# A change to a kernel

A Trainium2 kernel in raw Bass. Each change is traced through the code before it is run; then its result is given, and at the end why.

## The inputs

From the reference program:

~~~python
kernel_name = 'mk_xattn_seq_d1_seqx_r8_9db978'
~~~

The reference program's inputs, by name, type and shape:

~~~text
x: float32 [8, 56, 256]
ctx_2048: float32 [8, 1500, 256]
L0_xattn_ln1_scale: float32 [256]
L0_xattn_ln1_offset: float32 [256]
L0_xattn_wq1: float32 [256, 2048]
L0_xattn_bq1: float32 [2048]
L0_xattn_wk1: float32 [256, 2048]
L0_xattn_bk1: float32 [2048]
L0_xattn_wv1: float32 [256, 2048]
L0_xattn_bv1: float32 [2048]
L0_xattn_wo1: float32 [2048, 256]
L0_xattn_bo1: float32 [256]
L0_xattn_bias_k1: float32 [1, 1, 16, 128]
L0_xattn_bias_v1: float32 [1, 1, 16, 128]
L0_xattn_ln2_scale: float32 [256]
L0_xattn_ln2_offset: float32 [256]
L0_xattn_wq2: float32 [256, 2048]
L0_xattn_bq2: float32 [2048]
L0_xattn_wk2: float32 [256, 2048]
L0_xattn_bk2: float32 [2048]
L0_xattn_wv2: float32 [256, 2048]
L0_xattn_bv2: float32 [2048]
L0_xattn_wo2: float32 [2048, 256]
L0_xattn_bo2: float32 [256]
L0_xattn_bias_k2: float32 [1, 1, 16, 128]
L0_xattn_bias_v2: float32 [1, 1, 16, 128]
L0_xattn_ln_mlp_scale: float32 [256]
L0_xattn_ln_mlp_offset: float32 [256]
L0_xattn_w_fc1: float32 [256, 1024]
L0_xattn_b_fc1: float32 [1024]
L0_xattn_w_fc2: float32 [1024, 256]
L0_xattn_b_fc2: float32 [256]
~~~

## The kernel

This version passes the check below. Parts that the changes do not touch are left out, as marked.

~~~python
import concourse.bass as bass
from concourse import mybir
from contextlib import ExitStack
F32 = mybir.dt.float32
F32R = mybir.dt.float32r
ALU = mybir.AluOpType
ACT = mybir.ActivationFunctionType
X = mybir.AxisListType.X
ds = bass.ds
LAYERS, B, Q, D, H, K, T, F = 2, 8, 56, 256, 16, 128, 1500, 1024
P = 128
DC = D // P
ROWS = B * Q
RG = 4
RGP = ROWS // RG
# ... lines 16 to 25 left out
KEPT = (B - 1) * PIECES
BANK = 512
HALVES = 2
GT = (4, 3)
GROUPS = B * HALVES
STEPS = HALVES * NCT
LAYER_STEPS = B * STEPS
SUB_LAG, PV_LAG = 14, 17
# ... lines 34 to 39 stand in the diff
SPLIT_NEXT, SPLIT_SECOND = (12, 15), (0, 4)
QUARTER, QUARTERS = 32, 4
MOVES = QUARTERS * QUARTERS
TURNED = GROUPS - 1
TURN_STEP = 7
NAT_W = 2 * D + 2
FT = F // P
QUADS = H // 4
JOBS = 2 * H
SCALE = float(K) ** -0.5
LN_EPS = 1e-5
# ... lines 51 to 53 left out
COL_BQ = COL_LN + 3 * 2 * DC
COL_BV = COL_BQ + LAYERS * H
COL_B1 = COL_BV + LAYERS * H
N_COLS = COL_B1 + FT
INIT = 4
LN_CHAIN = 5
# ... lines 60 to 64 left out
def build(nc, x_rows, ctx_nat, ctx_tr, weights, cols, out_bias, head_rows, value_rows,
          ident_in, mask_in, pick_in, dk_rows, lb_flat, out):
    stack = ExitStack()
    with stack:
        place_at = [(nc.sbuf_base + 63) // 64 * 64]
        def sb(name, shape, dtype):
            size = 4
            for n in shape[1:]:
                size *= n
            at = place_at[0]
            place_at[0] += (size + 31) // 32 * 32
            return nc.alloc_sbuf_tensor_at(name, shape, dtype, offset=at)
        def sem(name):
            return stack.enter_context(nc.semaphore(name))
# ... lines 79 to 82 left out
        xres = sb("xres", [RGP, RG, D], F32)
        ident = sb("ident", [P, P], F32)
        filler = sb("filler", [P, P], F32)
        col = sb("col", [P, N_COLS], F32)
        bo = sb("bo", [RGP, D], F32)
        rden = sb("rden", [P, NT], F32)
        pn_extra = sb("pn_extra", [P, NT], F32)
        mx_part = sb("mx_part", [P, BLOCKS, GT[0] * BLOCKS], F32)
        mx_all = sb("mx_all", [P, GT[0] * BLOCKS], F32)
        g_cols = sb("g_cols", [P, DC, H], F32)
        cq = sb("cq", [H, LAYERS], F32)
        dv = sb("dv", [EXTRA, LAYERS, K], F32)
        mask = sb("mask", [EXTRA, H], F32)
        pick = sb("pick", [P, TQ, EXTRA], F32)
# ... lines 97 to 103 stand in the diff
        ln_r = sb("ln_r", [RGP, RG], F32)
        ln_b = sb("ln_b", [RGP, RG], F32)
        p80 = sb("p80", [EXTRA, ROWS], F32R)
        at_turn = place_at[0]
# ... lines 108 to 114 stand in the diff
        slots = [sb("slots0", [XT, NCT, GT[0] * P], F32)]
        at_slots1 = place_at[0]
        slots.append(sb("slots1", [XT, NCT, GT[1] * P], F32))
        at_qs = place_at[0]
        qs = [sb("qs0", [P, 2, DC, GT[0] * P], F32R)]
        at_qs1 = place_at[0]
        qs.append(sb("qs1", [P, 2, DC, GT[1] * P], F32R))
# ... lines 122 to 124 left out
        on = sb("on", [P, GT[0], D + 2], F32)
# ... lines 126 to 149 left out
        xn = sb("xn", [RGP, RG, D], F32)
# ... lines 151 to 156 left out
        hrow = sb("hrow", [H, 3, LAYERS, K], F32)
        vrow = sb("vrow", [EXTRA, 2, LAYERS, K], F32)
        hdiff = sb("hdiff", [H, LAYERS, K], F32)
        hprod = sb("hprod", [H, LAYERS, K], F32)
# ... lines 161 to 166 left out
        OT_LAST = bank[1]
        PICK_BANK, LB_BANK, IDLE_BANK = bank[2], bank[4], bank[1]
        LN_BANK = [bank[7], bank[2]]
        FIRST_BANKS = [bank[0], bank[1], bank[2], bank[3]]
        Q_BANK = [bank[0], bank[1], bank[3], bank[4]]
        QP_BANK = [[bank[5], bank[6]], [bank[7], bank[2]]]
        C_BANK = [bank[0], bank[1], bank[7], bank[2]]
# ... lines 174 to 180 stand in the diff
        nat_hi, nat_lo, tr_hi, tr_lo = sem("nat_hi"), sem("nat_lo"), sem("tr_hi"), sem("tr_lo")
        w_in = [sem(f"w_in{u}") for u in range(4)]
        w_hi, w_lo, w_used = sem("w_hi"), sem("w_lo"), sem("w_used")
        hrow_in, vrow_in = sem("hrow_in"), sem("vrow_in")
# ... lines 185 to 191 stand in the diff
        qp_mm, qp_out = sem("qp_mm"), sem("qp_out")
        lb_mm, lb_rows_ready, lb_written = sem("lb_mm"), sem("lb_rows_ready"), sem("lb_written")
        slot_row_in = [sem(f"slot_row_in{h}") for h in range(HALVES)]
        max_row_in = [sem(f"max_row_in{h}") for h in range(HALVES)]
        qs_hi, qs_lo = sem("qs_hi"), sem("qs_lo")
        first_qs_hi, first_qs_lo = sem("first_qs_hi"), sem("first_qs_lo")
        most_qs_hi = sem("most_qs_hi")
        s_mm, copied, max_done = sem("s_mm"), sem("copied"), sem("max_done")
# ... lines 200 to 202 left out
        sub_done, exp_hi, exp_done = sem("sub_done"), sem("exp_hi"), sem("exp_done")
        pt_lo, pv_mm = sem("pt_lo"), sem("pv_mm")
        rden_ready, pn_ready = sem("rden_ready"), sem("pn_ready")
        on_act, on_dve = sem("on_act"), sem("on_dve")
        ot_mm, ot_out, ot_last = sem("ot_mm"), sem("ot_out"), sem("ot_last")
        turned, moved = sem("turned"), sem("moved")
        pn_picked = sem("pn_picked")
        dv80_step, p80_hi, p80_lo = sem("dv80_step"), sem("p80_hi"), sem("p80_lo")
        dvm_ready, oth_early, oth_hi, oth_lo = sem("dvm_ready"), sem("oth_early"), sem("oth_hi"), sem("oth_lo")
        oth_used = sem("oth_used")
        c_mm, c_hi, c_lo, g32_ready = sem("c_mm"), sem("c_hi"), sem("c_lo"), sem("g32_ready")
# ... lines 214 to 231 stand in the diff
                eng.sem_inc(counter, INIT)
        qt_tiles = qt[:].rearrange("p n c r -> p c n r")
        def head_rows_of(h):
            return qt[:].rearrange("p n c (h e) -> p c n h e", h=H, e=TQ)[:, :, :, ds(h, 1)].rearrange(
                "p c n a e -> p c n (a e)")
        def of_tiles(ap):
            return ap.rearrange("p (n r) -> p n r", r=P)
# ... lines 239 to 282 left out
        def _(sp):
            def load_weight(job, u, products):
                sp.wait_ge(w_lo, INIT + job - 3)
                settle(sp)
                if products is not None:
                    sp.wait_ge(gp_ready, INIT + products)
                    settle(sp)
                sp.dma_start(w_raw[u][:], weights[ds(job, 1)].rearrange("a p n -> (a p) n")).then_inc(w_in[u], 16)
            def load_bias(m):
                sp.wait_ge(xb_ready, INIT + m * RG)
                sp.dma_start(bo[:], out_bias[m:m + 1, :].rearrange("a n -> (a n)").partition_broadcast(RGP)).then_inc(
                    bo_in, 16)
            def load_dk_first(m):
                sp.wait_ge(gp_used, INIT + m * H)
                sp.dma_start(dk_first[:], dk_rows[m:m + 1, 0:4 * K].rearrange(
                    "a n -> (a n)").partition_broadcast(P)).then_inc(dk_first_in, 16)
            def load_dk_rest(m, part):
                sp.dma_start(dk_rest[:, part * 4 * K:(part + 1) * 4 * K], dk_rows[
                    m:m + 1, (part + 1) * 4 * K:(part + 2) * 4 * K].rearrange("a n -> (a n)").partition_broadcast(P)).then_inc(
                    dk_rest_in, 16)
            def load_nat(batch, n, p):
                sp.wait_ge(nat_lo, INIT + n)
                settle(sp)
                sp.dma_start(nat_stage[:], ctx_nat[ds(batch, 1), ds(p, 1)].rearrange(
                    "a b t c d -> (a b t) c d")).then_inc(nat_in, 16)
            def load_tr(batch, n, p):
                sp.wait_ge(tr_lo, INIT + n)
                settle(sp)
                sp.dma_start(tr_stage[:], ctx_tr[ds(batch, 1), ds(p, 1)].rearrange(
                    "a b p c t -> (a b p) c t")).then_inc(tr_in, 16)
# ... lines 313 to 327 stand in the diff
                sp.wait_ge(c_mm, INIT + l * H)
                settle(sp)
                load_dk_rest(l, 0)
                if l == 0:
                    load_nat(0, 0, 0)
                    load_tr(0, 0, 0)
                for quad in range(QUADS - 1):
                    for u in range(4):
                        load_weight(l * JOBS + quad * 4 + (u + 4), u, l * H + quad * 4 + (u + 1))
# ... lines 337 to 347 left out
                def load_extra(b, h, first):
                    if not first:
                        sp.wait_ge(mt_turned, INIT + l * GROUPS + b * 2 + (h - 1))
                        settle(sp)
                    sp.dma_start(t_max[h][CT:XT, :], extra_row(b, h)).then_inc(max_row_in[h], 16)
                    if not first:
                        sp.wait_ge(pt_lo, INIT + l * LAYER_STEPS + b * STEPS + (h * NCT - STEPS + 1))
                        settle(sp)
                    sp.dma_start(slots[h][CT:XT, 0, :], extra_row(b, h)).then_inc(slot_row_in[h], 16)
                def move_context(b, h, quarters=range(QUARTERS)):
                    sp.wait_ge(turned, INIT + l * TURNED + b * 2 + (h + 1))
                    settle(sp)
# ... lines 360 to 402 left out
                if l == 0:
                    sp.dma_start(mask[:], mask_in).then_inc(consts_in, 16)
                    sp.dma_start(pick[:], pick_in).then_inc(consts_in, 16)
# ... lines 406 to 409 left out
                sp.wait_ge(pt_lo, INIT + l * LAYER_STEPS + (LAYER_STEPS - NCT))
                settle(sp)
                for u in range(4):
                    load_weight(l * JOBS + (H + u), u, l * H + (H - 3 + u))
                move_context(B - 1, 0)
                if l + 1 < LAYERS:
                    sp.wait_ge(moved, INIT + (l + 1) * (TURNED * MOVES * 16))
                    load_dk_first(l + 1)
                with sp.Fori(0, QUADS) as quad:
                    for u in range(4):
                        load_weight(l * JOBS + quad * 4 + (H + 4 + u), u, None)
            load_bias(LAYERS)
            for u in range(4):
                load_weight(LAYERS * JOBS + 4 + u, u, None)
# ... lines 424 to 428 left out
        def _(pool):
            def weight_lo(job, u):
                pool.wait_ge(w_hi, INIT + job + 1)
                settle(pool)
                nc.gpsimd.tensor_tensor(w[u][:, LO, :], w_raw[u][:], as_f32(w[u][:, HI, :]),
                                        ALU.subtract).then_inc(w_lo, 1)
            def nat_part_lo(n, p):
# ... lines 436 to 438 left out
                settle(pool)
                nc.gpsimd.tensor_tensor(lo_part, nat_stage[:], as_f32(hi_part), ALU.subtract).then_inc(nat_lo, 1)
            def tr_part_lo(n, p):
                hi_part, lo_part = piece_views(p)[2:]
                pool.wait_ge(tr_hi, INIT + n + 1)
                settle(pool)
                nc.gpsimd.tensor_tensor(lo_part, tr_stage[:], as_f32(hi_part), ALU.subtract).then_inc(tr_lo, 1)
            def split_q(b, h, half, n):
                src = qt_tiles[:, half, ds(b * TILES + h * GT[0], GT[h])]
                nc.gpsimd.tensor_copy(of_tiles(qs[h][:, HI, half]), src).then_inc(qs_hi, 1)
                pool.wait_ge(qs_hi, INIT + n + 1)
# ... lines 450 to 462 stand in the diff
            nc.gpsimd.memset(nat[96:P, 0, :], 0.0).then_inc(setup_step, 1)
            pool.wait_ge(setup_step, INIT + 2)
            settle(pool)
            nc.gpsimd.memset(nat[:, :, D:D + 2], 1.0).then_inc(setup_step, 1)
            pool.wait_ge(setup_step, INIT + 3)
            settle(pool)
# ... lines 469 to 475 stand in the diff
                weight_lo(u, u)
            pool.wait_ge(h_lo, INIT + DC)
            for u in range(2, 4):
                weight_lo(u, u)
            for l in range(LAYERS):
                with pool.Fori(0, QUADS - 1) as quad:
                    for u in range(4):
                        weight_lo(l * JOBS + quad * 4 + (u + 4), u)
# ... lines 484 to 490 left out
                def weights_lo(b, i, h, c):
                    pool.wait_ge(exp_done, INIT + l * LAYER_STEPS + b * STEPS + (i + 1))
                    settle(pool)
                    nc.gpsimd.tensor_tensor(split_weights(h, LO, c), logits(h, c),
                                            as_f32(split_weights(h, HI, c)), ALU.subtract).then_inc(pt_lo, 1)
                def batch_steps(b, first, last):
                    pieces = l * KEPT + b * PIECES
                    for k in range(STEPS):
# ... lines 499 to 501 left out
                        if k in SPLIT_SECOND:
                            half = SPLIT_SECOND.index(k)
                            if half == 0:
                                pool.wait_ge(s_mm, INIT + l * LAYER_STEPS + b * STEPS + 1)
                                settle(pool)
# ... lines 507 to 516 left out
                        for half in range(DC):
                            if k == SPLIT_NEXT[0 if first else half] and not last:
                                if half == 0:
                                    pool.wait_ge(s_mm, INIT + l * LAYER_STEPS + b * STEPS + NCT)
                                    settle(pool)
# ... lines 522 to 529 left out
                pool.wait_ge(pt_lo, INIT + (l + 1) * LAYER_STEPS)
                settle(pool)
                pool.wait_ge(dv_ready, INIT + 1)
                dv_l = dv[:, ds(l, 1), :].rearrange("p a k -> p (a k)")
                nc.gpsimd.tensor_copy(dv80[:], dv_l).then_inc(dv80_step, 1)
                pool.wait_ge(dv80_step, INIT + l * 2 + 1)
                settle(pool)
                nc.gpsimd.tensor_tensor(dv80[32:64], dv_l[32:64], as_f32(dv80[32:64]),
                                        ALU.subtract).then_inc(dv80_step, 1)
                pool.wait_ge(dv80_step, INIT + l * 2 + 2)
                def mask_values(h, u):
                    nc.gpsimd.tensor_tensor(dvm[u][:], as_f32(dv80[:]), mask[:, ds(h, 1)].to_broadcast([EXTRA, K]),
                                            ALU.mult).then_inc(dvm_ready, 1)
                pool.wait_ge(consts_in, 16 * N_CONSTS)
                weight_lo(l * JOBS + H, 0)
                for u in range(4):
                    mask_values(u, u)
                weight_lo(l * JOBS + (H + 1), 1)
                pool.wait_ge(oth_lo, INIT + l * H + 2)
                for u in range(2, 4):
                    weight_lo(l * JOBS + (H + u), u)
                with pool.Fori(0, QUADS - 1) as quad:
                    for u in range(4):
                        weight_lo(l * JOBS + quad * 4 + (H + 4 + u), u)
                        pool.wait_ge(c_mm, INIT + l * H + quad * 4 + (u + 1))
                        settle(pool)
# ... lines 556 to 562 stand in the diff
                    weight_lo((l + 1) * JOBS + u, u)
            for u in range(4):
                weight_lo(LAYERS * JOBS + 4 + u, u)
        @block.tensor
        def _(pe):
            mm = nc.tensor.matmul
            def keep_busy(n):
                for _ in range(n):
                    mm(IDLE_BANK[:, 0:P], filler[:], filler[:], start=True, stop=True)
            def norm_transposes(m):
                for g in range(RG):
                    pe.wait_ge(xn_act if g % 2 else xn_dve, INIT + m * (RG // 2) + g // 2 + 1)
                    settle(pe)
                    for c in range(DC):
                        last = nc.tensor.transpose(LN_BANK[c][:, g * RGP:(g + 1) * RGP],
                                                   xn[:, g, c * P:(c + 1) * P], ident[0:RGP, 0:RGP])
                        if g == RG - 1:
                            last.then_inc(xt_mm, 1)
            def first_blocks(m, job, banks, done):
# ... lines 582 to 584 left out
                pe.wait_ge(w_hi, INIT + job + 2)
                for c in range(DC):
                    pe.wait_ge(h_hi, INIT + m * DC + c + 1)
                    for u in range(2):
                        term(u, HI, HI, c)
                for u in range(2):
                    pe.wait_ge(w_lo, INIT + job + u + 1)
# ... lines 592 to 599 left out
            def residual(m):
                pe.wait_ge(xb_ready, INIT + m * RG + RG)
                for g in range(RG):
                    mm(Y_BANK[g][0:RGP, 0:D], ident[0:RGP, 0:RGP], xres[:, g, :], start=True, stop=False)
            def project(out_bank, u, job, moving, ready, more):
                pe.wait_ge(w_hi, INIT + job + 1)
                for a, m in TERMS:
                    if (a, m) == (LO, HI):
                        pe.wait_ge(w_lo, INIT + job + 1)
# ... lines 609 to 618 left out
            def carried_queries(u, n):
# ... lines 620 to 623 left out
                pe.wait_ge(qp_out, INIT + 2 * (n - 1))
                pe.wait_ge(q_hi, INIT + n + 1)
# ... lines 626 to 631 left out
            def score_chunk(h, c, k, first, first_of=None):
# ... lines 633 to 636 left out
                for half, a, m in terms:
                    if first_of is not None and (half, a) == (0, HI):
                        pe.wait_ge(first_qs_lo if m else first_qs_hi, INIT + first_of + 1)
# ... lines 640 to 650 left out
            def context_transposes(j0, j1, out_bank):
                n = j1 - j0
                for half in range(DC):
                    for j in range(j0, j1):
                        at = (half * n + (j - j0)) * P
                        last = nc.tensor.transpose(out_bank[:, at:at + P], on[:, j, half * P:(half + 1) * P], ident[:])
                last.then_inc(ot_mm, 1)
            def head_context(u, n, job, extra):
                s = u % 2
                pe.wait_ge(c_lo, INIT + n - 3)
                if extra:
                    project(C_BANK[u][:, 0:ROWS], u, job, lambda m, c: oth[s][:, m, c, :],
                            ((oth_hi, INIT + n + 1), (oth_lo, INIT + n + 1)), True).then_inc(oth_used, 1)
                    pe.wait_ge(dvm_ready, INIT + n + 1)
# ... lines 665 to 667 left out
            def first_contexts(n, job):
# ... lines 669 to 673 left out
                for u in range(2):
                    pe.wait_ge(dvm_ready, INIT + n + u + 1)
                    mm(C_BANK[u][:, 0:ROWS], dvm[u][:], p80[:], start=False, stop=True).then_inc(c_mm, 1)
            def row_group(u, g, first, last_head, terms=TERMS):
                rows = slice(g * RGP, (g + 1) * RGP)
                for a, m in terms:
                    last = mm(Y_BANK[g][0:RGP, 0:D], cs[u][:, a, rows], w[u][:, m, D:2 * D],
# ... lines 681 to 703 left out
            def output_quad(n, job, extra, first, last_quad):
                for u in range(4):
                    if not (last_quad and u >= 2):
                        head_context((u + 2) % 4, n + (u + 2), job + (u + 2), extra)
                        output_rows(u, n + u, first and u == 0 and not extra)
                if last_quad:
                    last_output_rows(n + 2)
# ... lines 711 to 717 stand in the diff
                def extra_logits():
                    pe.wait_ge(gp_used, INIT + (l + 1) * H)
                    settle(pe)
                    pe.wait_ge(q_lo, INIT + (l + 1) * H)
                    for c in range(DC):
                        last = mm(LB_BANK[0:H, 0:ROWS], g_cols[:, c, :], ht32[:, c, :],
                                  start=(c == 0), stop=(c == DC - 1))
                    last.then_inc(lb_mm, 1)
                def query_quad(quad, first_quad, last_quad):
                    for u in range(4):
                        ahead = u + 2 if first_quad and u == 0 else u + 1
                        if not (last_quad and u == 3) and not (first_quad and u == 1):
                            queries(ahead % 4, l * H + quad * 4 + ahead, l * JOBS + quad * 4 + ahead)
                        carried_queries(u, l * H + quad * 4 + u)
                first_blocks(l, l * JOBS, Q_BANK, q_mm)
                pe.wait_ge(saved, INIT + l * RG)
# ... lines 734 to 738 left out
                def group_contexts(b, i, h, c, out_banks, tail_exp):
                    if h == 0 and c % PCT == 0:
                        pe.wait_ge(nat_lo, INIT + l * KEPT + b * PIECES + (i // STEPS) * PIECES + c // PCT + 1)
                    order = (3, 0, 1, 2) if h == 0 else range(GT[h])
                    if tail_exp is not None:
                        pe.wait_ge(exp_hi, INIT + l * SUB_LAG + tail_exp + 1)
                    else:
                        pe.wait_ge(pt_lo, INIT + l * LAYER_STEPS + b * STEPS + (i + 1))
                    for j in order:
                        if c == 0 and j == 3:
                            pe.wait_ge(on_dve, INIT + l * (3 * B) + b * 3 + (i // STEPS) * 3 - 1)
                        elif c == 0 and out_banks is O_LAST and j < 2:
                            pe.wait_ge(copied, INIT + (l + 1) * LAYER_STEPS)
                        elif c == 0 and out_banks is O_LAST:
                            pe.wait_ge(on_act, INIT + (l + 1) * (2 * GROUPS) - 3)
                        elif c == 0 and j in (0, 2):
                            pe.wait_ge(on_act, INIT + l * (2 * GROUPS) + b * 4 + (i // NCT) * 2 + j // 2 - 1)
# ... lines 756 to 760 left out
                    if tail_exp is not None:
                        pe.wait_ge(pt_lo, INIT + l * LAYER_STEPS + b * STEPS + (i + 1))
# ... lines 763 to 765 left out
                def batch_steps(b, first, tail):
                    for k in range(PV_LAG if tail else STEPS):
# ... lines 768 to 770 left out
                        if not tail:
                            banks = len(FIRST_BANKS) if first and k < FIRST_WIDE else len(S_BANK)
                            if not (first and k < banks):
                                pe.wait_ge(copied, INIT + l * LAYER_STEPS + b * STEPS + (k + 1 - banks))
                            if c == 0 and not (first and h == 0):
                                pe.wait_ge(qs_lo, INIT + l * (2 * GROUPS - 2) + b * 4 + 2 * h)
                            if h == 0 and c % PCT == 0:
                                pe.wait_ge(tr_lo, INIT + l * KEPT + b * PIECES + c // PCT + 1)
# ... lines 779 to 788 left out
                pe.wait_ge(on_act, INIT + (l + 1) * (2 * GROUPS) - 2)
                pe.wait_ge(on_dve, INIT + (l + 1) * (3 * B) - 1)
                residual(l)
                pe.wait_ge(on_act, INIT + (l + 1) * (2 * GROUPS) - 1)
                pe.wait_ge(on_dve, INIT + (l + 1) * (3 * B))
                context_transposes(0, 2, OT_BANK)
                pe.wait_ge(on_act, INIT + (l + 1) * (2 * GROUPS))
                context_transposes(2, GT[1], OT_LAST)
                pe.wait_ge(consts_in, 16 * N_CONSTS)
                pe.wait_ge(pn_ready, INIT + (l + 1) * GROUPS)
                settle(pe)
# ... lines 800 to 803 left out
                heads, jobs = l * H, l * JOBS + H
# ... lines 805 to 812 left out
            pe.wait_ge(c_lo, INIT + LAYERS * H - 2)
            first_blocks(LAYERS, LAYERS * JOBS, C_BANK, c_mm)
            output_quad(LAYERS * H, LAYERS * JOBS, False, True, False)
            output_quad(LAYERS * H + 4, LAYERS * JOBS + 4, False, False, True)
        @block.scalar
        def _(act):
            go = nc.scalar.activation
            def weight_hi(job, u, n_raw):
# ... lines 821 to 826 stand in the diff
                    go(xn[:, g, :], Y_BANK[g][0:RGP, 0:D] if m else xres[:, g, :], ACT.Identity,
                       bias=ln_b[:, g:g + 1], scale=ln_r[:, g:g + 1]).then_inc(xn_act, 1)
            def norm(m):
                at = m * (2 * DC) + COL_LN
                act.wait_ge(xt_mm, INIT + m * DC + DC)
                go(ht[:, HI, 0, :], LN_BANK[0][:, 0:ROWS], ACT.Identity, bias=col[:, ds(at + DC, 1)],
                   scale=col[:, ds(at, 1)]).then_inc(h_hi, 1)
                act.wait_ge(h32_ready, INIT + m * DC + 1)
# ... lines 835 to 851 stand in the diff
                def query_hi(u, h):
                    act.wait_ge(q_mm, INIT + l * H + h + 1)
                    go(qh[u][:, HI, :], Q_BANK[u][:, 0:ROWS], ACT.Identity,
                       bias=col[:, ds(l * H + h + COL_BQ, 1)]).then_inc(q_hi, 1)
                def query_quad(quad, last_quad):
                    for u in range(4):
                        h = quad * 4 + u
                        if not (last_quad and u == 3):
                            query_hi((u + 1) % 4, quad * 4 + (u + 1))
                        if u == 0:
                            weight_hi(l * JOBS + quad * 4 + 3, 3, l * 8 + quad)
                        elif not last_quad:
                            weight_hi(l * JOBS + quad * 4 + (u + 3), u - 1, l * 8 + quad + 1)
                        if last_quad and u == 3:
                            act.wait_ge(qp_out, INIT + l * (2 * H) + 2 * (H - 1))
                            act.wait_ge(gp_used, INIT + (l + 1) * H)
                            for half in range(DC):
                                go(most_heads(qs[0][:, HI, half]), qt_tiles[:, half, first_at:first_at + GT[0], 0:LAST_HEAD],
                                   ACT.Copy).then_inc(most_qs_hi, 1)
                        act.wait_ge(qp_mm, INIT + l * H + h + 1)
                        for c in range(DC):
                            if c == 1:
# ... lines 874 to 879 stand in the diff
                query_quad(QUADS - 1, True)
                act.wait_ge(qp_out, INIT + (l + 1) * (2 * H))
                go(last_head(qs[0][:, HI]), qt_tiles[:, :, first_at:first_at + GT[0], LAST_HEAD:P], ACT.Copy).then_inc(first_qs_hi, 1)
                def weights_hi(b, i, h, c, tail=False):
                    act.wait_ge(sub_done, INIT + l * LAYER_STEPS + b * STEPS + (i + 1))
                    act.wait_ge(pv_mm, INIT + l * LAYER_STEPS + b * STEPS + (i + 1 - RING))
                    rounded = go(split_weights(h, HI, c), logits(h, c), ACT.Exp)
                    if tail:
                        rounded.then_inc(exp_hi, 1)
                    go(logits(h, c), logits(h, c), ACT.Exp).then_inc(exp_done, 1)
                def normalized(b, h, out_banks):
                    act.wait_ge(rden_ready, INIT + l * GROUPS + b * 2 + (h + 1))
                    act.wait_ge(turned, INIT + l * TURNED + b * 2 + h)
                    for j in range(0, GT[h], 2):
                        go(on[:, j], out_banks[j][:, 0:D + 2], ACT.Copy,
                           scale=rden[:, ds(batch_at(l, b) * TILES + (h * GT[0] + j), 1)]).then_inc(on_act, 1)
                def copy_first(n):
# ... lines 897 to 902 left out
                        act.wait_ge(s_mm, INIT + l * LAYER_STEPS + (n + 1))
                    go(slot(h, c), scores(h, n, True), ACT.Copy).then_inc(copied, 1)
                def batch_steps(b, first, tail):
                    for k in range(PV_LAG if tail else STEPS):
                        h, c = divmod(k, NCT)
                        group = l * GROUPS + b * 2 + h
                        if c == 5 and not first:
# ... lines 910 to 915 stand in the diff
                            for n in early:
                                if n < STEPS:
                                    copy_first(n)
                        if (i >= 0 or not first) and not (tail and i >= 0) and not (first and k >= FIRST_WIDE):
                            weights_hi(b, i, ph, pc, tail)
                        if not first and not tail:
                            if c == 0:
# ... lines 923 to 925 left out
                            go(slot(h, c), scores(h, k), ACT.Copy).then_inc(copied, 1)
                        if tail and k == 11:
                            weight_hi(l * JOBS + H, 0, l * 8 + 4)
# ... lines 929 to 934 left out
                for s in range(2):
                    go(by_tile(oth[s][:, HI])[:, :, early], head_rows_of(s)[:, :, early],
                       ACT.Copy).then_inc(oth_early, 1)
                for u in range(1, 4):
                    weight_hi(l * JOBS + (H + u), u, l * 8 + 4)
# ... lines 940 to 942 left out
                go(qt_tiles[:, :, last_at - GT[1]:last_at - 1],
                   OT_BANK[:, 0:DC * 2 * P].rearrange("p (c n r) -> p c n r", c=DC, r=P), ACT.Copy).then_inc(ot_out, 1)
                act.wait_ge(ot_out, INIT + l + 1)
                act.wait_ge(ot_last, INIT + l + 1)
                act.wait_ge(moved, INIT + (l + 1) * (TURNED * MOVES * 16))
                for s in range(2):
                    go(by_tile(oth[s][:, HI])[:, :, late], head_rows_of(s)[:, :, late],
                       ACT.Copy).then_inc(oth_hi, 1)
                act.wait_ge(pn_picked, INIT + l + 1)
                go(p80[:].rearrange("p (t e) -> p t e", e=TQ), PICK_BANK[0:EXTRA, 0:ROWS].rearrange(
                    "p (e t) -> p t e", e=TQ), ACT.Copy).then_inc(p80_hi, 1)
                def context_hi(h, s, free):
                    act.wait_ge(oth_used, INIT + free)
                    go(by_tile(oth[s][:, HI]), head_rows_of(h), ACT.Copy).then_inc(oth_hi, 1)
                def head_context(u, h):
                    act.wait_ge(c_mm, INIT + l * H + h + 1)
                    go(cs[u][:, HI, :], C_BANK[u][:, 0:ROWS], ACT.Identity,
                       bias=col[:, ds(l * H + h + COL_BV, 1)]).then_inc(c_hi, 1)
                for u in range(2):
                    context_hi(u + 2, u, l * H + (u + 1))
                    head_context(u, u)
                def output_quad(quad, first_quad, last_quad):
                    for u in range(4):
                        if first_quad and u == 0:
                            weight_hi(l * JOBS + (H + 4), 0, l * 8 + 5)
                        if not (last_quad and u >= 2):
# ... lines 969 to 981 stand in the diff
                    go(xres[:, g, :], Y_BANK[g][0:RGP, 0:D], ACT.Copy).then_inc(saved, 1)
            def gelu(f):
                n = LAYERS * H + f
                act.wait_ge(c_mm, INIT + n + 1)
                act.wait_ge(c_lo, INIT + n - 1)
                go(g32[f % 2][:], C_BANK[f % 4][:, 0:ROWS], ACT.Gelu,
                   bias=col[:, COL_B1 + f:COL_B1 + f + 1]).then_inc(g32_ready, 1)
                act.wait_ge(g32_ready, INIT + f + 1)
                go(cs[f % 4][:, HI, :], g32[f % 2][:], ACT.Copy).then_inc(c_hi, 1)
            for f in range(FT):
                gelu(f)
                if 2 <= f < 6:
                    weight_hi(LAYERS * JOBS + (f + 2), f - 2, LAYERS * 8 + 1)
        @block.vector
        def _(dve):
            V = nc.vector
            def rows_of(m, g):
                return Y_BANK[g][0:RGP, 0:D] if m else xres[:, g, :]
            def statistics(m, g):
                V.bn_stats(ln_stat[:, g, :], rows_of(m, g)).then_inc(ln_stats, 1)
            def aggregate(m, g):
                dve.wait_ge(ln_stats, INIT + m * RG + g + 1)
                V.bn_aggr(ln_mv[:, g, :], ln_stat[:, g, :]).then_inc(ln_aggr, 1)
            def norm(m, while_waiting):
# ... lines 1006 to 1013 stand in the diff
                dve.wait_ge(ln_chain, INIT + base + 3)
                V.scalar_tensor_tensor(ln_r[:], ln_u[:], 1.5, ln_y[:], ALU.add, ALU.mult).then_inc(ln_chain, 1)
                dve.wait_ge(ln_chain, INIT + base + 4)
                V.scalar_tensor_tensor(ln_b[:], ln_mv[:, :, 0], -1.0, ln_r[:], ALU.mult, ALU.mult).then_inc(ln_chain, 1)
# ... lines 1018 to 1025 stand in the diff
                        dve.wait_ge(h_hi, INIT + m * DC + 1)
                    at = m * (2 * DC) + (COL_LN + c)
                    V.tensor_scalar(ht32[:, c, :], LN_BANK[c][:, 0:ROWS], col[:, ds(at, 1)], col[:, ds(at + DC, 1)],
                                    ALU.mult, ALU.add).then_inc(h32_ready, 1)
                dve.wait_ge(h32_ready, INIT + m * DC + DC)
                for c in range(DC):
                    dve.wait_ge(h_hi, INIT + m * DC + c + 1)
                    V.tensor_tensor(ht[:, LO, c, :], ht32[:, c, :], as_f32(ht[:, HI, c, :]),
                                    ALU.subtract).then_inc(h_lo, 1)
            def add_bias(m):
                dve.wait_ge(bo_in, m * 16 + 16)
                dve.wait_ge(saved, INIT + m * RG)
# ... lines 1038 to 1059 left out
            def output_sum():
                dve.wait_ge(xb_ready, INIT + LAYERS * RG + RG)
                for g in range(RG):
                    rows_complete(LAYERS, LAYERS * JOBS + FT, g)
                    V.tensor_tensor(xres[:, g, :], Y_BANK[g][0:RGP, 0:D], xres[:, g, :], ALU.add).then_inc(x_ready, 1)
# ... lines 1065 to 1073 left out
            def bias_differences():
                dve.wait_ge(hrow_in, 16)
                V.tensor_tensor(hdiff[:], hrow[:, 0], hrow[:, 1], ALU.subtract).then_inc(dk_ready, 1)
                dve.wait_ge(dk_ready, INIT + 1)
                V.tensor_tensor(hprod[:], hdiff[:], hrow[:, 2], ALU.mult).then_inc(cq_step, 1)
# ... lines 1079 to 1083 left out
            V.memset(filler[:], 0.0).then_inc(filled, 1)
# ... lines 1085 to 1089 left out
            norm(0, bias_differences)
            value_difference()
            for l in range(LAYERS):
                first_at = batch_at(l, 0) * TILES
                def query_lo(u, h):
                    dve.wait_ge(q_hi, INIT + l * H + h + 1)
                    V.scalar_tensor_tensor(qh[u][:, LO, :], Q_BANK[u][:, 0:ROWS], col[:, ds(l * H + h + COL_BQ, 1)],
                                           as_f32(qh[u][:, HI, :]), ALU.add, ALU.subtract).then_inc(q_lo, 1)
                def query_quad(quad, first_quad, last_quad):
                    for u in range(4):
                        h = quad * 4 + u
                        if not (last_quad and u == 3) and not (first_quad and u == 0):
                            query_lo((u + 1) % 4, quad * 4 + (u + 1))
                        if u == 2 and not last_quad:
                            dve.wait_ge(dk_rest_in, quad * 16 + (l * (QUADS - 1) + 1) * 16)
                        if not (first_quad and u < 2) and not (last_quad and u >= 2):
# ... lines 1106 to 1120 left out
                for half in range(DC):
                    dve.wait_ge(most_qs_hi, INIT + l * DC + half + 1)
                    V.tensor_tensor(most_heads(qs[0][:, LO, half]), qt_tiles[:, half, first_at:first_at + GT[0], 0:LAST_HEAD],
                                    most_heads(as_f32(qs[0][:, HI, half])), ALU.subtract)
                dve.wait_ge(first_qs_hi, INIT + l + 1)
# ... lines 1126 to 1134 left out
                def shifted(b, i, h, c):
                    if c == 0:
                        dve.wait_ge(copied, INIT + l * LAYER_STEPS + b * STEPS + (i + NCT))
# ... lines 1138 to 1140 left out
                def chunk_max(b, k, h, c, first):
                    done = (l * GROUPS + b * 2 + h) * (NCT - 1)
                    from_copy = first and k != NCT - 1
                    if from_copy:
                        dve.wait_ge(copied, INIT + l * LAYER_STEPS + (k + 1))
                    else:
                        dve.wait_ge(s_mm, INIT + l * LAYER_STEPS + b * STEPS + (k + 1))
                    if c == 1:
                        dve.wait_ge(copied, INIT + l * LAYER_STEPS + b * STEPS + k)
# ... lines 1150 to 1196 left out
                def extra_weights(b, h):
                    dve.wait_ge(on_act, INIT + l * (2 * GROUPS) + b * 4 + (2 * h + 2))
# ... lines 1199 to 1250 left out
                dve.wait_ge(consts_in, 16 * N_CONSTS)
# ... lines 1252 to 1266 left out
                def head_context(u, h):
                    dve.wait_ge(c_hi, INIT + l * H + h + 1)
                    V.scalar_tensor_tensor(cs[u][:, LO, :], C_BANK[u][:, 0:ROWS], col[:, ds(l * H + h + COL_BV, 1)],
# ... lines 1270 to 1279 left out
                def output_quad(quad, last_quad):
                    for u in range(4):
                        if last_quad and l + 1 < LAYERS and u < 3:
# ... lines 1283 to 1285 left out
                        if not (last_quad and u >= 2):
                            head_context((u + 2) % 4, quad * 4 + (u + 2))
                        if not last_quad:
# ... lines 1289 to 1292 left out
                output_statistics(l + 1, (l + 1) * JOBS)
                norm(l + 1, fourth_product if l + 1 < LAYERS else lambda: None)
            for f in range(FT):
                dve.wait_ge(c_hi, INIT + LAYERS * H + f + 1)
                V.tensor_tensor(cs[f % 4][:, LO, :], g32[f % 2][:], as_f32(cs[f % 4][:, HI, :]),
                                ALU.subtract).then_inc(c_lo, 1)
                if f == 1:
                    add_bias(LAYERS)
            output_sum()
def kernel(**inputs):
# ... lines 1303 to 1318 left out
    cols = np.concatenate([*norms, both("bq").reshape(-1, P), both("bv").reshape(-1, P),
                           a["b_fc1"].reshape(FT, P)]).T
    bias_k, bias_v = both("bias_k").reshape(LAYERS, H, K), both("bias_v").reshape(LAYERS, H, K)
    bk, bv, bq = (both(n).reshape(LAYERS, H, K) for n in ("bk", "bv", "bq"))
# ... lines 1323 to 1330 left out
    arrays = {
        "x_rows": a["x"].reshape(RG, RGP, D).transpose(1, 0, 2),
# ... lines 1333 to 1335 left out
        "cols": cols,
# ... lines 1337 to 1339 left out
        "ident_in": np.eye(P, dtype=np.float32),
# ... lines 1341 to 1346 left out
    out = nc.dram_tensor("out_rows", (RGP, RG, D), F32, kind="ExternalOutput").ap()
    dk_rows = nc.dram_tensor("dk_rows", (LAYERS, H * K), F32, kind="Internal").ap()
    lb_flat = nc.dram_tensor("lb_flat", (LAYERS, NT * P), F32, kind="Internal").ap()
    build(nc, **aps, dk_rows=dk_rows, lb_flat=lb_flat, out=out)
    got = run(nc, [arrays], core_ids=[0]).results[0]["out_rows"]
    return got.transpose(1, 0, 2).reshape(B, Q, D)
~~~

## The check

Each version is built for the chip and then run in the instruction-level simulator with its race detector on. The run must end, and the outputs must be finite and agree with the reference within bounds. A version can fail by a data race, a semaphore race, a deadlock, NaN or inf, wrong values, a read of memory that it has not written, or a refusal by the build. The simulator fills memory that was never written with NaN and refuses most reads of bytes that still belong to an earlier tile.

## Change 1, to the kernel above

~~~diff
--- before.py
+++ after.py
@@ -34,6 +34,7 @@
 FIRST_SUMS = {17: (), 18: (), 19: (0, 1), 20: (2, 3)}
 AHEAD = 2
 FIRST_WIDE = 18
+EXP_TABLE = 4
 RING = 4
 NAT_STEPS = (9, 13, 17, 21)
 TR_STEPS = (18, 22, 26, 30)
@@ -97,7 +98,7 @@
         ln_stat = sb("ln_stat", [RGP, RG, 6], F32)
         ln_mv = sb("ln_mv", [RGP, RG, 2], F32)
         ln_v = sb("ln_v", [RGP, RG], F32)
-        minus_half = sb("minus_half", [RGP, RG], F32)
+        eps = sb("eps", [RGP, 1], F32)
         ln_y = sb("ln_y", [RGP, RG], F32)
         ln_t = sb("ln_t", [RGP, RG], F32)
         ln_u = sb("ln_u", [RGP, RG], F32)
@@ -108,7 +109,7 @@
         dk_first = sb("dk_first", [P, 4 * K], F32)
         g_prod = [sb(f"g_prod{s}", [P, DC, K], F32) for s in range(2)]
         assert place_at[0] - at_turn == GT[0] * D * 4
-        act_ready = sb("act_ready", [P, 1], F32)
+        act_ready = sb("act_ready", [RGP, 1], F32)
         N_TR, N_NAT = DC * 2 * T, NCT * NAT_W
         ctx = sb("ctx", [P, N_TR + N_NAT], F32R)
         at_slots0 = place_at[0]
@@ -174,7 +175,7 @@
         Y_BANK = [bank[3], bank[4], bank[6], bank[5]]
         zeroed, filled = sem("zeroed"), sem("filled")
         x_in = [sem(f"x_in{g}") for g in range(RG)]
-        tables_in, consts_in, bo_in = sem("tables_in"), sem("consts_in"), sem("bo_in")
+        ident_read, cols_in, consts_in, bo_in = sem("ident_read"), sem("cols_in"), sem("consts_in"), sem("bo_in")
         setup_step = sem("setup_step")
         cq_step, cq_ready, dv_ready = sem("cq_step"), sem("cq_ready"), sem("dv_ready")
         nat_in, tr_in = sem("nat_in"), sem("tr_in")
@@ -185,7 +186,7 @@
         dk_ready, dk_written = sem("dk_ready"), sem("dk_written")
         dk_first_in, dk_rest_in = sem("dk_first_in"), sem("dk_rest_in")
         gp_ready, gp_used = sem("gp_ready"), sem("gp_used")
-        ln_stats, ln_aggr, ln_chain, ln_pow = sem("ln_stats"), sem("ln_aggr"), sem("ln_chain"), sem("ln_pow")
+        ln_stats, ln_aggr, ln_chain, ln_root = sem("ln_stats"), sem("ln_aggr"), sem("ln_chain"), sem("ln_root")
         xn_dve, xn_act, xt_mm = sem("xn_dve"), sem("xn_act"), sem("xt_mm")
         h32_ready, h_hi, h_lo = sem("h32_ready"), sem("h_hi"), sem("h_lo")
         q_mm, q_hi, q_lo = sem("q_mm"), sem("q_hi"), sem("q_lo")
@@ -214,18 +215,18 @@
         y_mm, xb_ready, saved, x_ready = sem("y_mm"), sem("xb_ready"), sem("saved"), sem("x_ready")
         out_written = sem("out_written")
         settled = sem("settled")
-        N_TABLES, N_CONSTS = 2, 2
+        N_CONSTS = 2
         def settle(eng):
             eng.sem_inc(settled, 1)
         started_by = {
             "pe": [w_used, xt_mm, q_mm, qp_mm, lb_mm, s_mm, pv_mm, ot_mm, pn_picked, oth_used, c_mm, y_mm],
-            "act": [saved, xn_act, w_hi, h_hi, q_hi, qp_out, most_qs_hi, first_qs_hi, copied, exp_hi, exp_done, on_act, ot_out,
+            "act": [saved, ln_root, xn_act, w_hi, h_hi, q_hi, qp_out, most_qs_hi, first_qs_hi, copied, exp_hi, exp_done, on_act, ot_out,
                     p80_hi, oth_early, oth_hi, c_hi, g32_ready],
             "dve": [filled, x_ready, ln_stats, ln_aggr, ln_chain, xn_dve, h32_ready, h_lo, dk_ready, cq_step, cq_ready,
                     dv_ready, gp_ready, gp_used, q_lo, first_qs_lo, lb_rows_ready, nat_hi, tr_hi, max_done,
                     mt_turned, mt_reduced, mt_gathered, max_spread, shift_ready, rows_set, sub_done, rden_ready, pn_ready, on_dve, ot_last, turned, moved, p80_lo,
                     oth_lo, c_lo, xb_ready],
-            "pool": [zeroed, setup_step, nat_lo, tr_lo, w_lo, ln_pow, qs_hi, qs_lo, pt_lo, dv80_step, dvm_ready],
+            "pool": [zeroed, setup_step, nat_lo, tr_lo, w_lo, qs_hi, qs_lo, pt_lo, dv80_step, dvm_ready],
         }
         def start(eng, name):
             for counter in started_by[name]:
@@ -313,15 +314,14 @@
             for g in range(2):
                 sp.dma_start(xres[:, g], x_rows[:, g]).then_inc(x_in[g], 16)
             sp.dma_start(hrow[:], head_rows).then_inc(hrow_in, 16)
-            sp.dma_start(ident[:], ident_in).then_inc(tables_in, 16)
-            sp.dma_start(col[:], cols).then_inc(tables_in, 16)
-            sp.wait_ge(dk_ready, INIT + 1)
-            sp.dma_start(dk_rows.rearrange("l (h k) -> h l k", h=H), hdiff[:]).then_inc(dk_written, 16)
+            sp.dma_start(ident[:], ident_in).then_inc(ident_read, 16)
             sp.wait_ge(zeroed, INIT + 1)
             for g in range(3):
                 sp.dma_start(vrow[32 * g:32 * g + H], value_rows).then_inc(vrow_in, 16)
             for u in range(2, 4):
                 sp.dma_start(w_raw[u][:], weights[u]).then_inc(w_in[u], 16)
+            sp.wait_ge(dk_ready, INIT + 1)
+            sp.dma_start(dk_rows.rearrange("l (h k) -> h l k", h=H), hdiff[:]).then_inc(dk_written, 16)
             sp.wait_ge(dk_written, 16)
             load_dk_first(0)
             for l in range(LAYERS):
@@ -450,13 +450,9 @@
                 settle(pool)
                 nc.gpsimd.tensor_tensor(of_tiles(qs[h][:, LO, half]), src, of_tiles(as_f32(qs[h][:, HI, half])),
                                         ALU.subtract).then_inc(qs_lo, 1)
-            def norm(m):
-                pool.wait_ge(ln_chain, INIT + m * LN_CHAIN + 1)
-                settle(pool)
-                nc.gpsimd.tensor_tensor(ln_y[:], ln_v[:], minus_half[:], ALU.pow).then_inc(ln_pow, 1)
             start(pool, "pool")
             nc.gpsimd.memset(vrow[:], 0.0).then_inc(zeroed, 1)
-            nc.gpsimd.memset(minus_half[:], -0.5).then_inc(setup_step, 1)
+            nc.gpsimd.memset(eps[:], LN_EPS).then_inc(setup_step, 1)
             nat = as_f32(ctx[:, N_TR:N_TR + N_NAT]).rearrange("p (t d) -> p t d", t=NCT)
             pool.wait_ge(setup_step, INIT + 1)
             settle(pool)
@@ -469,7 +465,6 @@
             nc.gpsimd.memset(nat[0:CT, :, D + 1], 0.0).then_inc(setup_step, 1)
             pool.wait_ge(setup_step, INIT + 4)
             settle(pool)
-            norm(0)
             pool.wait_ge(xn_dve, INIT + RG // 2)
             pool.wait_ge(xn_act, INIT + RG // 2)
             for u in range(2):
@@ -556,7 +551,6 @@
                         mask_values(quad * 4 + (u + 4), u)
                 for u in range(2):
                     weight_lo((l + 1) * JOBS + u, u)
-                norm(l + 1)
                 pool.wait_ge(xn_dve, INIT + (l + 2) * (RG // 2))
                 pool.wait_ge(xn_act, INIT + (l + 2) * (RG // 2))
                 for u in range(2, 4):
@@ -711,7 +705,7 @@
             start(pe, "pe")
             pe.wait_ge(filled, INIT + 1)
             keep_busy(20)
-            pe.wait_ge(tables_in, 16 * N_TABLES)
+            pe.wait_ge(ident_read, 16)
             norm_transposes(0)
             keep_busy(4)
             for l in range(LAYERS):
@@ -821,6 +815,9 @@
                 act.wait_ge(w_in[u], n_raw * 16 + 16)
                 act.wait_ge(w_used, INIT + job - 3)
                 go(w[u][:, HI, :], w_raw[u][:], ACT.Copy).then_inc(w_hi, 1)
+            def root(m):
+                act.wait_ge(ln_aggr, INIT + m * RG + RG)
+                go(ln_y[:], ln_mv[:, :, 1], ACT.Abs_reciprocal_sqrt, bias=eps[:]).then_inc(ln_root, 1)
             def norm_rows(m):
                 act.wait_ge(ln_chain, INIT + m * LN_CHAIN + LN_CHAIN)
                 for g in range(1, RG, 2):
@@ -835,17 +832,21 @@
                 go(ht[:, HI, 1, :], ht32[:, 1, :], ACT.Copy).then_inc(h_hi, 1)
             for g in range(2, RG):
                 act.dma_start(xres[:, g], x_rows[:, g]).then_inc(x_in[g], 16)
+            act.dma_start(col[:], cols).then_inc(cols_in, 16)
             for u in range(2):
                 act.dma_start(w_raw[u][:], weights[u]).then_inc(w_in[u], 16)
             start(act, "act")
-            act.wait_ge(filled, INIT + 1)
-            go(act_ready[:], filler[:, 0:1], ACT.Copy)
+            act.wait_ge(setup_step, INIT + 1)
+            settle(act)
+            go(act_ready[:], eps[:], ACT.Abs_reciprocal_sqrt)
+            root(0)
             for u in range(3):
                 act.wait_ge(w_in[u], 16)
                 go(w[u][:, HI, :], w_raw[u][:], ACT.Copy).then_inc(w_hi, 1)
+                if u == 0:
+                    norm_rows(0)
                 if u == 1:
-                    norm_rows(0)
-                    act.wait_ge(tables_in, 16 * N_TABLES)
+                    act.wait_ge(cols_in, 16)
                     norm(0)
             for l in range(LAYERS):
                 first_at = batch_at(l, 0) * TILES
@@ -874,6 +875,8 @@
                                 act.wait_ge(w_used, INIT + l * JOBS + h + 1)
                             go(head_rows_of(h)[:, c], QP_BANK[u % 2][c][:, 0:ROWS].rearrange("p (n e) -> p n e", e=TQ),
                                ACT.Copy, scale=SCALE).then_inc(qp_out, 1)
+                if l == 0:
+                    act.wait_ge(dk_written, 16)
                 query_hi(0, 0)
                 with act.Fori(0, QUADS - 1) as quad:
                     query_quad(quad, False)
@@ -910,6 +913,8 @@
                             normalized(b - 1, h, O_BANK)
                         i, ph, pc = lagging(k, SUB_LAG)
                         if first:
+                            if k == EXP_TABLE:
+                                go(act_ready[:], eps[:], ACT.Exp)
                             if k >= FIRST_WIDE:
                                 weights_hi(b, i, ph, pc)
                             early = range(k, k + AHEAD + 1) if k == SUB_LAG else [k + AHEAD * (k > SUB_LAG)]
@@ -969,13 +974,18 @@
                             head_context((u + 2) % 4, quad * 4 + (u + 2))
                         if not last_quad:
                             context_hi(quad * 4 + (u + 4), u % 2, l * H + quad * 4 + (u + 3))
-                        if not (first_quad and u == 0) and not (last_quad and u == 3 and l + 1 < LAYERS):
+                        if not (first_quad and u == 0) and not (last_quad and u == 3):
                             weight_hi(l * JOBS + quad * 4 + (H + 4 + u), u, l * 8 + quad + 5)
+                        if last_quad and u == 1:
+                            go(act_ready[:], eps[:], ACT.Abs_reciprocal_sqrt)
                 output_quad(0, True, False)
                 with act.Fori(1, QUADS - 1) as quad:
                     output_quad(quad, False, False)
                 output_quad(QUADS - 1, False, True)
+                root(l + 1)
                 norm_rows(l + 1)
+                if l + 1 == LAYERS:
+                    weight_hi(LAYERS * JOBS + 3, 3, LAYERS * 8)
                 norm(l + 1)
                 act.wait_ge(xn_dve, INIT + (l + 2) * (RG // 2))
                 for g in range(RG):
@@ -1006,8 +1016,8 @@
                 base = m * LN_CHAIN
                 dve.wait_ge(ln_aggr, INIT + m * RG + RG)
                 V.tensor_scalar(ln_v[:], ln_mv[:, :, 1], LN_EPS, None, ALU.add).then_inc(ln_chain, 1)
-                while_waiting()
-                dve.wait_ge(ln_pow, INIT + m + 1)
+                dve.wait_ge(ln_chain, INIT + base + 1)
+                dve.wait_ge(ln_root, INIT + m + 1)
                 V.scalar_tensor_tensor(ln_t[:], ln_v[:], -0.5, ln_y[:], ALU.mult, ALU.mult).then_inc(ln_chain, 1)
                 dve.wait_ge(ln_chain, INIT + base + 2)
                 V.tensor_tensor(ln_u[:], ln_t[:], ln_y[:], ALU.mult).then_inc(ln_chain, 1)
@@ -1018,8 +1028,9 @@
                 for g in range(0, RG, 2):
                     V.tensor_scalar(xn[:, g, :], rows_of(m, g), ln_mv[:, g, 0:1], ln_r[:, g:g + 1],
                                     ALU.subtract, ALU.mult).then_inc(xn_dve, 1)
+                while_waiting()
                 if m == 0:
-                    dve.wait_ge(tables_in, 16 * N_TABLES)
+                    dve.wait_ge(cols_in, 16)
                 for c in (1, 0):
                     dve.wait_ge(xt_mm, INIT + m * DC + DC)
                     if c == 0:
~~~

### Trace

1. Hunks in order.
- `EXP_TABLE = 4` is added.
- `minus_half` [RGP, RG] becomes `eps` [RGP, 1].
- `act_ready` shrinks from P to RGP partitions.
- `tables_in` splits into `ident_read` and `cols_in`.
- `ln_pow` (Pool) becomes `ln_root` (ACT), and the `started_by` lists follow.
- SP loads `ident` only, and its `dk_rows` store moves below the `vrow` and `w_raw[2..3]` loads.
- Pool loses `norm` at both call sites and its memset now fills `eps`.
- PE waits on `ident_read`.
- ACT gains `root`, the `col` load, a new first activation, `norm_rows(0)` one trip earlier, a `dk_written` wait, an Exp on `act_ready`, an Abs_reciprocal_sqrt on `act_ready`, and a moved `weight_hi` for job LAYERS*JOBS+3.
- DVE waits on `ln_chain` +1 and `ln_root`, and calls `while_waiting()` after the `xn` rows.

2. Layout. ROWS = 8*56 = 448 and RGP = 112. In `sb`, `minus_half` took 4*4 = 16 bytes, rounded to 32. `eps` takes 4 bytes, rounded to 32. `act_ready` is 4 bytes per partition before and after, rounded to 32. Every later address is unchanged, so no explicit overlay moves and the `at_turn` assert holds.

3. Is `eps` written before ACT reads it? Pool's `start` brings `setup_step` to 4, and `memset(eps[:], LN_EPS).then_inc(setup_step, 1)` makes it 5. ACT runs `act.wait_ge(setup_step, INIT + 1)`, which is 5. The next memset that raises it stands behind Pool's own wait for 5, so only one increment can satisfy the wait. `eps` is never written again. The later reads, in `root`, Exp and the preload, need nothing more.

4. Operands of `root`. Input `ln_mv[:, :, 1]` is [112, 4] at step 2, output `ln_y` is [112, 4], and bias is [112, 1]. All are fp32 in SBUF. Per the Trainium skill's page "ScalarE: Activation LUTs", func(scale*in+bias) accepts a per-partition bias, so this yields 1/sqrt(var+eps). The page warns about `Rsqrt` and `Reciprocal`; the member here is another one, and the Trainium skill does not give its accuracy. Does an approximate root harm the result? DVE computes t = -0.5*v*y, u = t*y, r = (u+1.5)*y, one Newton step. A relative error e becomes about 1.5*e*e, so even 1e-4 falls below fp32 rounding. `ln_v` carries the same LN_EPS.

5. Semaphores of the chain, m = 0. DVE's four `aggregate` calls take `ln_aggr` to INIT+4, and ACT waits for INIT+4. DVE increments `ln_chain` to INIT+1 and waits for it, then for `ln_root` INIT+1. T, u, r and b bring `ln_chain` to INIT+5, the value `norm_rows(0)` waits for. For m = 2: `ln_aggr` INIT+12, `ln_root` INIT+3, base 10, end INIT+15. The added `ln_chain` wait covers DVE's own read of `ln_v`, which formerly came through Pool.

6. Can `root(m+1)` overwrite `ln_y` while DVE still reads it for m? `root(m+1)` waits for `ln_aggr` of m+1, which DVE issues long after the chain of m, and that chain's waits saw its readers finish. ACT's read of `ln_mv` finishes before `ln_root`, hence before the next `bn_aggr`. Both directions are ordered.

7. Startup cycle? ACT issues its DMAs for `xres` 2 and 3, `col` and `w_raw` 0 and 1 before any wait. `root(0)` needs the DVE statistics, which need `xres`. DVE then needs `ln_root`. ACT does `w[0]`, then `norm_rows(0)` needs `ln_chain` +5, which DVE supplies with nothing more from ACT after `root(0)`. PE needs `ident_read`, `xn_dve` and `xn_act`. DVE runs `bias_differences` on `hrow_in`, from an unblocked SP load, and then waits for `cols_in` and `xt_mm`. SP reaches its `dk_ready` wait after its loads; `zeroed` comes from Pool's first memset. No loop closes.

8. ACT's new wait `dk_written >= 16` at l = 0: the store depends on `dk_ready`, issued by DVE inside `norm(0)`, before DVE needs any query. SP's earlier waits are independent of queries. It therefore ends. It also keeps ACT's query writes after the DMA's read of `hdiff`. The placement lines for `hdiff` are left out, so what it shares cannot be read. DVE's own reads in `bias_differences` precede its `h_lo` increments, which feed the query products.

9. `col` readers: ACT's `norm(0)` follows `cols_in`; DVE's `ht32` follows its `cols_in` wait. Later bias reads follow on the same engines. PE reads `ident` only after `ident_read`, and one DMA supplies exactly 16. Each new DMA semaphore has one DMA.

10. Removal of Pool's `norm(0)`: it had put DVE behind `setup_step` 4, and so behind the `nat` memsets. Could DVE's `nat` high parts now collide with them? Pool's `weight_lo` calls come after the last memset and its wait. PE's first blocks wait for `w_lo` before completing `q_mm`, then `q_hi` and `query_lo` follow. DVE staging work inside the layer is behind that path. Nothing printed touches `nat` earlier; the staging lines themselves are left out.

11. Removal of `norm(l+1)` on Pool: next stand `xn_dve` and `xn_act` waits at INIT+(l+2)*2, themselves after the DVE chain. Two DVE rows and two ACT rows per norm give 4 at l = 0 above INIT, matching. No orphan waiter on `ln_pow` remains in the printed lines.

12. The moved `weight_hi`. Old call at l = 1, quad 3, u 3: job 32+12+16+4+3 = 67, n_raw 8+3+5 = 16. New call: job 2*32+3 = 67, index 3, n_raw 16. The count agrees. ACT has no later `w_hi` increment before it, so order is kept. Pool needs jobs 64 and 65 before its norm waits, both made in quad 3 at u 0 and 1. Job 67 is needed only after `xn_act`, and `norm_rows(2)` now precedes it. `w_used` INIT+64 comes from already issued output products. For l = 0 that call was skipped before too; `query_quad` makes it.

13. Repeated `act_ready` writes on ACT carry no semaphore. Nothing reads them, and the many completed waits between them order the writes. Exp at k = 4 runs once per layer in the `first` batch, touches no PSUM, and gives a finite 1.00001.

14. `while_waiting` for m = 1 is `fourth_product`, whose body is left out. It previously ran before the root result was consumed, when ACT and PE had given nothing of this norm, so its waits are satisfiable at the later place. Running it after the `xn` increments lets PE transpose meanwhile.

15. Weighing. No fault was found. The riskiest access is ACT's root, writing `ln_y` from `ln_mv` between two DVE uses; it is closed by `act.wait_ge(ln_aggr, ...)` on one side and `dve.wait_ge(ln_root, INIT + m + 1)` on the other. Residual risk is the unseen overlay around `hdiff` now that it is written later, which the `dk_written` wait addresses. The forecast is a pass.

Verdict before the run: it passes the check (chance of passing: 77 in 100).

### Result

The version passed the check. It also gave the right result on a Trainium2 chip.

## Why change 1 passed

A near version failed with a data race:

~~~text
RaceCondition: Single-core race (core 0)
WRITE(qt_49) without proper synchronization with prior op READ(hdiff_122) that updates dk_written to 16, but this WRITE only waited on dk_written >= 0. The prior op is SDMA packets on HWDGE queue of SP (qSPDynamicHW) engines 0,1,2,3,4,5,6,7,8,9,10,11,12,13,14,15 (#9 on engine 0).
Prior Instruction I-138 :  SP DMACopy wait:S[dk_ready]>=5 out=[dt.float32@dk_rows_set:[[128, 16], [2048, 2], [1, 128]]] in=[dt.float32@hdiff_122_set:[[256, 16], [128, 2], [1, 128]]] queue=qSPDynamicHW mode=Copy oob_is_err=True cce_op=AluOpType.bypass single_packet=False ant_dge_precooked=True  update:S[dk_written]+=16
[cut]
~~~

From that version to this one:

~~~diff
--- before.py
+++ after.py
@@ -876,4 +876,6 @@
                             go(head_rows_of(h)[:, c], QP_BANK[u % 2][c][:, 0:ROWS].rearrange("p (n e) -> p n e", e=TQ),
                                ACT.Copy, scale=SCALE).then_inc(qp_out, 1)
+                if l == 0:
+                    act.wait_ge(dk_written, 16)
                 query_hi(0, 0)
                 with act.Fori(0, QUADS - 1) as quad:
~~~

The place most open to breaking is the `dk_rows` store, which reads `hdiff`. The message shows that a write of `qt_49` conflicts with that read, so the two tensors likely share bytes; the placement lines are left out. The conflicting write is likely ACT's `go(head_rows_of(h)[:, c], ...)`, whose engine and id are cut.

`act.wait_ge(dk_written, 16)` at l == 0 stands before `query_hi(0, 0)`, so every ACT write of `qt` follows the full count. The near version differs only by lacking it, and its message says so: the write "only waited on dk_written >= 0", while I-138 brings the count to 16. The rule comes from the message and from the DMA skill page: only the full count means that the DMA is done.

The original passing kernel had no such ACT wait. There the store was issued on SP before the `w_raw[2]` load, and ACT waited for `w_in[2]`. The DMA page says that a later descriptor's completion on a queue implies that earlier ones have finished reading, and outer dims 16 and 128 both give k = 16. That order likely protected `hdiff`. With the store now issued after those loads, it no longer does.

The wait cannot hang: before the store SP waits only for `zeroed`, from Pool's first memset, and for `dk_ready`, which DVE raises inside `norm(0)` after `ln_root`; ACT issues `root(0)` before it reaches this wait.

The trace in hindsight. The forecast was right. Step 8 decided it: it saw that the new wait keeps ACT's query writes behind the DMA read of `hdiff`, and that the wait can be met. Step 15 ranked `ln_y` as the riskiest access and kept `hdiff` as residual risk; the near run shows that `hdiff` was the live one. Step 8 left the overlay open, and the message settles that `qt` and `hdiff` conflict. Step 14 rested on the left-out `fourth_product`, and step 10 partly on left-out staging lines; the pass settles both for the simulator. The chip run gave the right result with the approximate root that step 4 argued for.

To carry over. When a DMA that reads an on-chip buffer is issued later, find who next writes bytes sharing its place, and check that this writer is ordered after that DMA's read, for example by a wait for that DMA's full count or for a later DMA on the same queue and engines that still follows it.
